# A change to a kernel

A Trainium2 kernel in raw Bass. Each change is traced through the code before it is run; then its result is given, and at the end why.

## The inputs

From the reference program:

~~~python
kernel_name = 'mk_gnn_resnorm_d2_gnn_r16_554ca6'
~~~

The reference program's inputs, by name, type and shape:

~~~text
x: float32 [6250, 256]
src: int32 [100000]
dst: int32 [100000]
edge_type_3: int32 [100000]
node_type_4: int32 [6250]
L0_gnn_W: float32 [256, 256]
L1_gnn_W_Q: float32 [3, 4, 8, 32, 32]
L1_gnn_W_K: float32 [3, 4, 8, 32, 32]
L1_gnn_W_V: float32 [3, 4, 8, 32, 32]
L1_gnn_W_E: float32 [3, 3, 8, 32, 32]
L1_gnn_mu: float32 [3, 8, 3]
L1_gnn_Wo: float32 [3, 256, 256]
L1_gnn_bo: float32 [3, 256]
L1_gnn_ln1_g: float32 [3, 256]
L1_gnn_ln1_b: float32 [3, 256]
L1_gnn_ln2_g: float32 [3, 256]
L1_gnn_ln2_b: float32 [3, 256]
L1_gnn_w1: float32 [3, 256, 1024]
L1_gnn_b1: float32 [3, 1024]
L1_gnn_w2: float32 [3, 1024, 256]
L1_gnn_b2: float32 [3, 256]
L1_gnn_out_g: float32 [256]
L1_gnn_out_b: float32 [256]
~~~

## The kernel

This version passes the check below. Parts that the changes do not touch are left out, as marked.

~~~python
import concourse.bass as bass
from concourse import mybir
from contextlib import ExitStack
F32 = mybir.dt.float32
I32 = mybir.dt.int32
BF16 = mybir.dt.bfloat16
ALU = mybir.AluOpType
ACT = mybir.ActivationFunctionType
AX = mybir.AxisListType
PE_ENGINE = mybir.EngineType.PE
DVE_ENGINE = mybir.EngineType.DVE
P = 128
N, E, D = 6250, 100000, 256
LAYERS, HEADS, HD = 3, 8, 32
NODE_TYPES, EDGE_TYPES = 4, 3
HIDDEN = 4 * D
WINDOWS = 50
# ... lines 18 to 22 left out
BLOCK = 8
# ... lines 24 to 33 left out
EPS = 1e-5
# ... lines 35 to 37 left out
UROW = D + HEADS
# ... lines 39 to 44 left out
def need(eng, sem, value):
    if isinstance(value, int) and value <= 0:
        return
    eng.wait_ge(sem, value)
def need_apart(eng, sem, value):
    if isinstance(value, int) and value <= 0:
        return
    eng.wait_ge(sem, value)
    eng.nop(nofuse=True)
# ... lines 54 to 58 left out
    _, words = nc.values_load_multi_w_load_instructions(
        row[0:1, bass.ds(start, count)], [engine],
        skip_runtime_bounds_check_because="windows are clamped to 0..WINDOWS-1 where they are computed")
    return words
RSQRT_SIGNALS = 11
SEED = 0x5F3759DF
def reciprocal_sqrt(v, value, root, bits, half, done, count):
    at = [count]
# ... lines 67 to 72 left out
    for _ in range(3):
# ... lines 74 to 88 left out
        turned = ctx.enter_context(nc.semaphore("const_turned"))
# ... lines 90 to 92 left out
            def _(sp):
                sp.wait_ge(cleared, 1)
                sp.dma_start(type_rows[0:whole, :],
                             g.node_type[0:whole * P].rearrange("(w p) -> w p", p=P)).then_inc(loaded, 16)
                sp.dma_start(type_rows[whole:whole + 1, 0:N - whole * P],
                             g.node_type[whole * P:N].rearrange("(w p) -> w p", w=1)).then_inc(loaded, 16)
            @block.tensor
            def _(t):
                t.wait_ge(made, 6)
                t.wait_ge(masks, 3)
                t.transpose(g.ps[:, 0, 0:WINDOWS], type_rows_f[:], g.ident[0:WINDOWS, 0:WINDOWS]).then_inc(turned, 1)
# ... lines 104 to 139 left out
        def sb(name, shape, dt=F32):
            return ctx.enter_context(nc.sbuf_tensor(name, shape, dt))
        def sem(name):
            s = ctx.enter_context(nc.semaphore(name))
            sems.append(s)
            return s
# ... lines 146 to 166 left out
        loaded, pad_set, vec, turned, columned, hot_ready, hot_used = (
            sem("ix_loaded"), sem("ix_pad"), sem("ix_vec"), sem("ix_turned"), sem("ix_columned"),
            sem("ix_hot"), sem("ix_hot_used"))
        parted, counted, deg_ready, diag_ready, spread, pick_ready, picked, evac, stored, idx_ready = (
            sem("ix_parted"), sem("ix_counted"), sem("ix_deg"), sem("ix_diag"), sem("ix_spread"),
            sem("ix_pick"), sem("ix_picked"), sem("ix_evac"), sem("ix_stored"), sem("ix_idx"))
        ps = g.ps
# ... lines 174 to 367 left out
def block_records(nc, g):
    QUAD = 4
    TURNS = BLOCKS // QUAD
    with ExitStack() as ctx:
        def sb(name, shape, dt=F32):
            return ctx.enter_context(nc.sbuf_tensor(name, shape, dt))
        def sem(name):
            s = ctx.enter_context(nc.semaphore(name))
            sems.append(s)
            return s
# ... lines 378 to 384 left out
        keyed, turned, copied, ends_ready, crossed, vec, rec_ready, stored, rec_free = (
            sem("br_keyed"), sem("br_turned"), sem("br_copied"), sem("br_ends"), sem("br_crossed"),
            sem("br_vec"), sem("br_rec"), sem("br_stored"), sem("br_free"))
        with nc.Block() as block:
            @block.sync
            def _(sp):
                sp.sem_inc(rec_free, 1)
                with sp.Fori(0, TURNS) as i:
                    sp.wait_ge(rec_ready, i + 1)
                    sp.dma_start(g.rec_d[bass.ds(QUAD * i, QUAD)].rearrange("b p r -> p b r"), rec[:]).then_inc(stored, 16)
                    sp.wait_ge(stored, 16 * i + 16)
                    sp.sem_inc(rec_free, 1)
# ... lines 397 to 408 left out
            def _(act):
                with act.Fori(0, TURNS) as i:
                    act.wait_ge(turned, i + 1)
                    act.copy(kt[:], g.ps[:, 0, :].rearrange("p (q e) -> p q e", q=QUAD)).then_inc(copied, 1)
# ... lines 413 to 461 left out
def gcn_edges(nc, g):
    with ExitStack() as ctx:
        def sb(name, shape, dt=F32):
            return ctx.enter_context(nc.sbuf_tensor(name, shape, dt))
        def sem(name):
            s = ctx.enter_context(nc.semaphore(name))
            sems.append(s)
            return s
        sems = []
        rows = sb("gc_rows", [P, 2 * RING, D])
# ... lines 472 to 478 left out
        dist_ready, hot_ready, summed, added = sem("gc_dist_ready"), sem("gc_hot_ready"), sem("gc_summed"), sem("gc_added")
# ... lines 480 to 558 left out
def scale_nodes(nc, g):
    with ExitStack() as ctx:
        x = ctx.enter_context(nc.sbuf_tensor("sn_x", [P, 2, D], F32))
        xs = ctx.enter_context(nc.sbuf_tensor("sn_xs", [P, 2, D], F32))
        loaded = [ctx.enter_context(nc.semaphore(f"sn_loaded{b}")) for b in range(2)]
        stored = [ctx.enter_context(nc.semaphore(f"sn_stored{b}")) for b in range(2)]
        scaled = ctx.enter_context(nc.semaphore("sn_scaled"))
        TURNS = WINDOWS // 2
        with nc.Block() as block:
            @block.sync
            def _(sp):
                def load(i):
                    for b in range(2):
                        need(sp, scaled, 2 * i + b - 1)
                        sp.dma_start(x[:, b, :], g.x_d[bass.ds(P * (2 * i + b), P), :]).then_inc(loaded[b], 16)
                load(0)
                with sp.Fori(1, TURNS) as i:
                    load(i)
            @block.vector
            def _(v):
                def scale(i):
                    for b in range(2):
                        factor = g.dis[:, bass.ds(2 * i + b, 1)]
                        v.wait_ge(loaded[b], 16 * i + 16)
                        need(v, stored[b], 16 * i)
                        v.tensor_scalar(xs[:, b, :], x[:, b, :], factor, None,
                                        ALU.mult).then_inc(scaled, 1)
                scale(0)
                with v.Fori(1, TURNS) as i:
                    scale(i)
            @block.scalar
            def _(act):
                def store(i):
                    for b in range(2):
                        act.wait_ge(scaled, 2 * i + b + 1)
                        act.dma_start(g.xs_d[bass.ds(P * (2 * i + b), P), :], xs[:, b, :]).then_inc(stored[b], 16)
                store(0)
                with act.Fori(1, TURNS) as i:
                    store(i)
# ... lines 598 to 603 stand in the diff
            return ctx.enter_context(nc.sbuf_tensor(name, shape, dt))
        def sem(name):
            s = ctx.enter_context(nc.semaphore(name))
            sems.append(s)
# ... lines 608 to 716 stand in the diff
        def sb(name, shape, dt=F32):
            return ctx.enter_context(nc.sbuf_tensor(name, shape, dt))
        def sem(name):
            s = ctx.enter_context(nc.semaphore(name))
            sems.append(s)
            return s
        sems = []
        wk = sb("pj_wk", [P, HEADS, HD])
        wkt = sb("pj_wkt", [HD, HEADS, P])
# ... lines 726 to 733 left out
        w_in, kt_turned, kt_copied, w_mixed, mu_scaled, w_ready = (
            sem("pj_w_in"), sem("pj_kt_turned"), sem("pj_kt_copied"), sem("pj_w_mixed"), sem("pj_mu_scaled"),
            sem("pj_w_ready"))
        x_in = [sem(f"pj_x_in{b}") for b in range(2)]
        stored = [sem(f"pj_stored{b}") for b in range(2)]
        masked, turned, copied, mixed, out_v, out_k, out_q = (
            sem("pj_masked"), sem("pj_turned"), sem("pj_copied"), sem("pj_mixed"), sem("pj_out_v"), sem("pj_out_k"),
            sem("pj_out_q"))
        TURNS = WINDOWS // 2
        ps = g.ps
# ... lines 744 to 758 left out
                def store(i):
                    for b in range(2):
                        n = 2 * i + b
                        sp.wait_ge(out_k, n + 1)
                        rows = g.tab_d[:, bass.ds(P * n, P), :].rearrange("t p c -> p t c")
                        sp.dma_start(rows[:, :, 0:D], ks[:, b].rearrange("p t h e -> p t (h e)")).then_inc(stored[b], 16)
                        sp.dma_start(rows[:, :, D:ROW],
                                     vs[:, b].rearrange("p h e -> p (h e)")[:, None, :]
                                     .to_broadcast([P, EDGE_TYPES, D])).then_inc(stored[b], 16)
# ... lines 768 to 783 left out
                def turn(n, b):
                    t.wait_ge(masked, n + 1)
                    need(t, copied, n)
                    for h in range(HEADS):
                        tr = t.transpose(ps[:, h // 4, (h % 4) * P:(h % 4 + 1) * P],
                                         xm[:, b, h].rearrange("p t d -> p (t d)"), g.ident[:])
                    tr.then_inc(turned, 1)
                def mix(n, b):
                    t.wait_ge(copied, n + 1)
                    need(t, out_v, 3 * (n - 1))
                    need(t, out_k, n - 1)
                    for k, heads in enumerate(BANK_HEADS):
                        for h in heads:
                            mm = t.matmul(bank(b, k)[:, h - heads[0]], xmt[:, b, h, :], w[:, h], start=True, stop=True)
                    mm.then_inc(mixed, 1)
# ... lines 799 to 810 left out
                def load(i, b):
                    need(act, masked, 2 * i + b - 1)
                    act.dma_start(x[:, b, :], g.x_d[bass.ds(P * (2 * i + b), P), :]).then_inc(x_in[b], 16)
# ... lines 814 to 817 left out
                def copy(n, b):
                    act.wait_ge(turned, n + 1)
                    need(act, mixed, n - 1)
                    act.copy(xmt[:, b].rearrange("p (k h) n -> p k (h n)", k=2), ps[:, 0:2, :]).then_inc(copied, 1)
# ... lines 822 to 832 left out
                def turn(i, more=True):
                    copy(2 * i, 0)
                    if more:
                        load(i + 1, 0)
                    out(i - 1, 1)
                    copy(2 * i + 1, 1)
                    if more:
                        load(i + 1, 1)
                    out(i, 0)
# ... lines 842 to 894 left out
SOFT_TURN, SOFT_CROSS, SOFT_OUT, SOFT_RESCALE = 2, 3, 4, 7
def attention_edges(nc, g, layer):
    with ExitStack() as ctx:
        def sb(name, shape, dt=F32):
            return ctx.enter_context(nc.sbuf_tensor(name, shape, dt))
        def sem(name):
            s = ctx.enter_context(nc.semaphore(name))
            sems.append(s)
            return s
# ... lines 904 to 922 left out
        fade = sb("at_fade", [P, 2, HEADS])
# ... lines 924 to 926 left out
        before = PASS_LANDED * (layer + 1)
        (dist_ready, hot_ready, turned, copied, q_ready, multiplied, scored, weighed, summed, added) = (
            sem("at_dist_ready"), sem("at_hot_ready"), sem("at_turned"), sem("at_copied"), sem("at_q_ready"),
            sem("at_multiplied"), sem("at_scored"), sem("at_weighed"), sem("at_summed"), sem("at_added"))
        (scores_turned, soft, ends_ready, crossed, less_ready, less_turned, faded, weights_ready, rescaled) = (
            sem("at_scores_turned"), sem("at_soft"), sem("at_ends_ready"), sem("at_crossed"),
            sem("at_less_ready"), sem("at_less_turned"), sem("at_faded"),
            sem("at_weights_ready"), sem("at_rescaled"))
        ps = g.ps
        TURN_BANK, Q_BANK, SUM_BANK, SOFT_BANK = 0, 2, 4, 6
# ... lines 937 to 945 left out
        def soft_block(i, k, stage):
            if k % BLOCK != stage:
                return None
            b = 2 * i + k // BLOCK - 1
            if isinstance(b, int) and not 0 <= b < BLOCKS:
                return None
            return b, (k // BLOCK - 1) % 2
        with nc.Block() as block:
# ... lines 954 to 1011 left out
                def turn(i):
                    steps(i, lambda k, at: emit(k, at, i))
# ... lines 1014 to 1061 left out
                def turn(i):
                    windows = []
                    steps(i, lambda k, at: emit(k, at, i, windows))
# ... lines 1065 to 1069 left out
            def _(v):
                def emit(k, at, i, windows):
# ... lines 1072 to 1088 left out
                    if weigh_now:
# ... lines 1090 to 1093 left out
                        values = kv[:, 2 * slot:2 * slot + 2, D:ROW].rearrange("p j (h e) -> p j h e", h=HEADS)
# ... lines 1095 to 1097 left out
                    if maxima:
                        b, par = maxima
                        v.wait_ge(scores_turned, b + 1)
                        v.wait_ge(rec_in[par], 8 * (b - par) + 16)
                        need(v, crossed, b)
                        v.tensor_tensor(ends[:, CROSS - 1:CROSS], g.tile_hot[:, TILES - 1:TILES],
                                        ends_max[:, 1 - par, 1:2], ALU.mult)
                        v.tensor_scalar(floor[:], ps[:, SOFT_BANK + par, SCORES_T], FLOOR, None, ALU.max).then_inc(soft, 1)
                    if across:
# ... lines 1107 to 1112 stand in the diff
                        v.wait_ge(multiplied, n + 1)
                        if u == 0:
                            need(v, scores_turned, 2 * turn + par - 1)
                        v.tensor_reduce(score[:, par, 2 * u:2 * u + 2, :],
                                        kv[:, 2 * slot:2 * slot + 2, 0:D].rearrange("p j (h e) -> p j h e", h=HEADS),
                                        AX.X, ALU.add).then_inc(scored, 1)
                    if k == 0:
                        windows.extend(load_words(nc, g.window_rows[0:1, g.shifts.index(LAG_ADD)], DVE_ENGINE, RING * i, RING))
                    if maxima:
                        b, par = maxima
                        v.wait_ge(soft, 8 * b + 2)
                        v.tensor_tensor_scan(run[:], rec[:, par, REC_PEN:REC_PEN + P], floor[:], 0.0, ALU.add,
                                             ALU.max).then_inc(soft, 1)
                    if across:
                        b, par = across
                        v.wait_ge(soft, 8 * b + 6)
                        v.tensor_tensor(fall[:], ps[:, SOFT_BANK + par, P + CROSS - 1:P + CROSS], ends_max[:, par, 0:1],
                                        ALU.subtract).then_inc(soft, 1)
# ... lines 1131 to 1144 stand in the diff
                        keep = g.keep[:, bass.ds(n, 1)]
                        v.wait_ge(summed, n + 1)
                        need(v, added, n)
                        if slot % BLOCK == 0:
                            v.wait_ge(rescaled, 2 * turn + slot // BLOCK + 1)
                        v.scalar_tensor_tensor(out=rows, in0=rows, scalar=keep,
                                               in1=ps[:, SUM_BANK + slot % 2, 0:UROW], op0=ALU.mult, op1=ALU.add).then_inc(added, 1)
                    if maxima:
                        b, par = maxima
# ... lines 1154 to 1161 left out
                    if across:
                        b, par = across
# ... lines 1164 to 1171 left out
                        v.tensor_tensor(less[:], ps[:, SOFT_BANK + par, SCORES_T], top_all[:], ALU.subtract).then_inc(less_ready, 1)
                def turn(i):
                    windows = []
                    steps(i, lambda k, at: emit(k, at, i, windows))
                v.memset(ends_max[:], 0.0).then_inc(soft, 1)
                v.wait_ge(soft, 1)
                turn(0)
                with v.Fori(1, ROUNDS) as i:
# ... lines 1180 to 1212 stand in the diff
            return ctx.enter_context(nc.sbuf_tensor(name, shape, dt))
        def sem(name):
            s = ctx.enter_context(nc.semaphore(name))
            sems.append(s)
            return s
# ... lines 1218 to 1224 left out
        rows = sb("an_rows", [P, 6, D])
# ... lines 1226 to 1229 left out
        at = sb("an_at", [P, 2, 2, P])
        xb = sb("an_xb", [P, 2, 2, D])
        y = sb("an_y", [P, 2, D])
        yn = sb("an_yn", [P, 2, D])
        yg = sb("an_yg", [P, 2, D])
        zn = sb("an_zn", [P, 2, D])
        zg = sb("an_zg", [P, 2, D])
        scratch = NormTiles(sb, "an")
        x1 = sb("an_x1", [P, 2, 2, D])
        x1b = sb("an_x1b", [P, 2, 2, D])
# ... lines 1240 to 1242 left out
        w_in = sem("an_w_in")
        x_in = [sem(f"an_x_in{b}") for b in range(2)]
        stored = [sem(f"an_stored{b}") for b in range(2)]
        (b1_turned, b1_copied, shared, averaged, a_turned, a_copied, attended, vec1, x1_ready, x1_turned, x1_copied,
         hidden, activated, fed, vec2, normed, x_biased, x1_biased, gained) = (
            sem("an_b1_turned"), sem("an_b1_copied"), sem("an_shared"), sem("an_averaged"), sem("an_a_turned"),
# ... lines 1249 to 1271 stand in the diff
                sp.dma_start(wo[:], g.wo[bass.ds(layer, 1)].rearrange("a (c k) n -> k (a c) n", c=2)).then_inc(w_in, 16)
                for k, dram in enumerate((g.bo, g.ln1_g, g.ln1_b, g.b2, g.ln2_g, g.ln2_b)):
                    sp.dma_start(rows[:, k, :], dram[bass.ds(layer, 1), :].to_broadcast([P, D])).then_inc(w_in, 16)
                sp.dma_start(b1_row[:], g.b1[bass.ds(layer, 1)].rearrange("a (c k) -> (a c) k", c=HC)).then_inc(w_in, 16)
                sp.dma_start(w1[:], g.w1[bass.ds(layer, 1)].rearrange("a (c k) n -> k (a c) n", c=2)).then_inc(w_in, 16)
                sp.dma_start(w2[:], g.w2[bass.ds(layer, 1)].rearrange("a (c k) n -> k (a c) n", c=HC)).then_inc(w_in, 16)
                def emit(n, b, i):
                    if real(n):
                        need(sp, x_biased, n - 1)
                        sp.dma_start(x[:, b], g.x_d[bass.ds(2 * P * n, 2 * P), :].rearrange("(a p) c -> p a c", a=2)).then_inc(x_in[b], 16)
                    if real(n - 2):
# ... lines 1283 to 1289 stand in the diff
            def _(t):
                t.wait_ge(w_in, 16 * 10)
                t.transpose(ps[:, 2, 0:HC], b1_row[:], g.ident[0:HC, 0:HC]).then_inc(b1_turned, 1)
                t.wait_ge(b1_copied, 1)
                def emit(n, b, i):
                    if real(n):
                        t.wait_ge(averaged, n + 1)
                        need(t, a_copied, n)
                        for q in range(4):
                            tr = t.transpose(ps[:, 0, q * P:(q + 1) * P], a[:, b, q // 2, (q % 2) * P:(q % 2 + 1) * P], g.ident[:])
                        tr.then_inc(a_turned, 1)
                    if real(n - 2):
                        t.wait_ge(activated, HC * (n - 1))
                        need(t, vec2, CHAIN2 * (n - 3) + 1)
                        for w in range(2):
                            for c in range(HC):
                                mm = t.matmul(ps[:, 7, w * D:(w + 1) * D], ht[:, c, w * P:(w + 1) * P], w2[:, c, :],
                                              start=c == 0, stop=c == HC - 1)
                        mm.then_inc(fed, 1)
                    if real(n - 1):
                        t.wait_ge(x1_ready, n)
                        need(t, x1_copied, n - 1)
                        for c in range(2):
                            for w in range(2):
                                q = 2 * c + w
                                tr = t.transpose(ps[:, 2, q * P:(q + 1) * P], x1[:, 1 - b, w, c * P:(c + 1) * P], g.ident[:])
                        tr.then_inc(x1_turned, 1)
                    if real(n):
                        t.wait_ge(a_copied, n + 1)
                        need(t, vec1, CHAIN1 * (n - 1) + 1)
                        for w in range(2):
                            for c in range(2):
                                mm = t.matmul(ps[:, 1, w * D:(w + 1) * D], at[:, w, c, :], wo[:, c, :], start=c == 0, stop=c == 1)
                        mm.then_inc(attended, 1)
                    if real(n - 1):
                        t.wait_ge(x1_copied, n)
                        for f in range(HC):
                            if f % 2 == 0:
                                need(t, activated, HC * (n - 2) + f + 2)
                            for c in range(2):
                                mm = t.matmul(ps[:, 3 + f // 2, (f % 2) * 2 * P:(f % 2 + 1) * 2 * P],
# ... lines 1331 to 1337 stand in the diff
                act.copy(b1[:], ps[:, 2, 0:HC]).then_inc(b1_copied, 1)
                act.wait_ge(b1_copied, 1)
                def emit(n, b, i):
                    if real(n):
                        act.wait_ge(a_turned, n + 1)
                        need(act, attended, n)
                        act.copy(at[:].rearrange("p w c n -> p (w c n)"), ps[:, 0, :]).then_inc(a_copied, 1)
                    if real(n - 1):
                        act.wait_ge(x1_turned, n)
                        need(act, hidden, HC * (n - 1))
                        act.copy(x1t[:].rearrange("p c w n -> p (c w n)"), ps[:, 2, :]).then_inc(x1_copied, 1)
                        need(act, fed, n - 1)
                        for f in range(HC):
# ... lines 1351 to 1357 stand in the diff
                def emit(n, b, i):
                    if real(n):
                        pool.wait_ge(x_in[b], 16 * i + 16)
                        need(pool, vec1, CHAIN1 * (n - 2) + 1)
                        nc.gpsimd.tensor_tensor(xb[:, b], x[:, b], both(rows[:, BO]), ALU.add).then_inc(x_biased, 1)
                    if real(n - 2):
                        need(pool, normed, n - 2)
                        pool.wait_ge(vec2, CHAIN2 * (n - 1))
                        nc.gpsimd.tensor_tensor(zg[:], zn[:], both(rows[:, LN2_G]), ALU.mult).then_inc(gained, 1)
                        pool.wait_ge(gained, n - 1)
                        need(pool, stored[b], 16 * (i - 1))
                        nc.gpsimd.tensor_tensor(out[:, b], zg[:], both(rows[:, LN2_B]), ALU.add).then_inc(normed, 1)
# ... lines 1370 to 1376 stand in the diff
                def average(n, b):
                    sums = g.sums[:, bass.ds(2 * UROW * n, 2 * UROW)].rearrange("p (w c) -> p w c", w=2)
                    need(v, a_turned, n - 1)
                    v.tensor_scalar(some[:, b], sums[:, :, D:UROW], SOFT_EPS, None, ALU.add).then_inc(shared, 1)
# ... lines 1381 to 1383 left out
                    v.tensor_tensor(a[:, b].rearrange("p w (h e) -> p w h e", h=HEADS),
                                    sums[:, :, 0:D].rearrange("p w (h e) -> p w h e", h=HEADS),
                                    part[:, b, :, :, None].to_broadcast([P, 2, HEADS, HD]), ALU.mult).then_inc(averaged, 1)
                average(0, 0)
                def emit(n, b, i):
                    if real(n + 1):
                        average(n + 1, 1 - b)
                    if real(n - 2):
                        v.wait_ge(fed, n - 1)
                        v.wait_ge(x1_biased, n - 1)
                        count = CHAIN2 * (n - 2)
                        v.tensor_tensor(y[:], ps[:, 7, :].rearrange("p (w c) -> p w c", w=2), x1b[:, b], ALU.add).then_inc(vec2, 1)
                        v.wait_ge(vec2, count + 1)
                        need(v, gained, n - 2)
                        layer_norm(v, y, scratch, zn, vec2, count + 1)
                    if real(n):
                        v.wait_ge(attended, n + 1)
                        v.wait_ge(x_biased, n + 1)
                        count = CHAIN1 * n
                        v.tensor_tensor(y[:], ps[:, 1, :].rearrange("p (w c) -> p w c", w=2), xb[:, b], ALU.add).then_inc(vec1, 1)
                        v.wait_ge(vec1, count + 1)
                        layer_norm(v, y, scratch, yn, vec1, count + 1)
# ... lines 1406 to 1412 stand in the diff
        def sb(name, shape, dt=F32):
            return ctx.enter_context(nc.sbuf_tensor(name, shape, dt))
        def sem(name):
            s = ctx.enter_context(nc.semaphore(name))
# ... lines 1417 to 1486 stand in the diff
          "L1_gnn_ln2_b", "L1_gnn_w1", "L1_gnn_b1", "L1_gnn_w2", "L1_gnn_b2", "L1_gnn_out_g", "L1_gnn_out_b"]
def gnn_kernel(nc, ins, out):
    g = Shared()
# ... lines 1490 to 1492 left out
    def dram(name, shape, dt=F32):
        return nc.dram_tensor(name, shape, dt, kind="Internal").ap()
    g.x_d = dram("x_state", (NPAD, D))
    g.x1_d = dram("x_first", (NPAD, D))
# ... lines 1497 to 1500 left out
    with ExitStack() as ctx:
        def sb(name, shape, dt=F32):
            return ctx.enter_context(nc.sbuf_tensor(name, shape, dt))
        g.ps = ctx.enter_context(nc.psum_tensor("ps", [P, 8, 512], F32))
        g.ident = sb("ident", [P, P])
        g.iota = sb("iota", [P, P])
        g.ones = sb("ones", [P, P])
        g.zeros = sb("zeros", [P, D])
# ... lines 1509 to 1512 left out
        g.dis = sb("dis", [P, WINDOWS])
# ... lines 1514 to 1516 left out
        g.sums = sb("sums", [P, (WINDOWS + 1) * UROW])
        g.landed = [ctx.enter_context(nc.semaphore(f"landed{k}")) for k in range(RING)]
        constants(nc, g)
        with nc.sbuf_tensor("before", [P, BLOCKS], F32) as g.before, \
# ... lines 1521 to 1548 left out
~~~

## The check

Each version is built for the chip and then run in the instruction-level simulator with its race detector on. The run must end, and the outputs must be finite and agree with the reference within bounds. A version can fail by a data race, a semaphore race, a deadlock, NaN or inf, wrong values, a read of memory that it has not written, or a refusal by the build. The simulator fills memory that was never written with NaN and refuses most reads of bytes that still belong to an earlier tile. The race detector takes semaphore waits and drains, with what follows from them, as order. Queue order serves between TensorE's matmuls and transposes, except in the row-tile case below; on another engine it does not order a compute instruction's write after an earlier compute instruction's read, whatever the distance. It also counts as data races, when nothing orders them, two engines on one PSUM bank and 32-partition quadrant, reads included; two matmuls from different row tiles of one tiling mode into one bank and quadrant; and two Pool instructions in which different Q7 cores both read or both write the same 16 partitions, the cores being counted from each operand's start partition. A wait on an engine's compute instruction covers its earlier compute instructions. Most reads of SBUF or PSUM bytes last written under another tensor's name are refused, padding included.

## Change 1, to the kernel above

~~~diff
--- before.py
+++ after.py
@@ -598,6 +598,49 @@
                 for b in range(2):
                     act.wait_ge(stored[b], 16 * TURNS)
         end_phase(nc, loaded + stored + [scaled])
+class NormTiles:
+    def __init__(self, sb, name):
+        self.stat = sb(name + "_stat", [P, 2, 6])
+        self.mom = sb(name + "_mom", [P, 2, 2])
+        self.var = sb(name + "_var", [P, 2])
+        self.rstd = sb(name + "_rstd", [P, 2])
+        self.bits = sb(name + "_bits", [P, 2], I32)
+        self.half = sb(name + "_half", [P, 2])
+NORM_SIGNALS = 4 + RSQRT_SIGNALS
+def layer_norm(v, y, s, out, done, count):
+    for a in range(2):
+        d = v.bn_stats(s.stat[:, a, :], y[:, a, :])
+    d.then_inc(done, 1)
+    need_apart(v, done, count + 1)
+    for a in range(2):
+        d = v.bn_aggr(s.mom[:, a, :], s.stat[:, a, :])
+    d.then_inc(done, 1)
+    v.wait_ge(done, count + 2)
+    v.tensor_scalar(s.var[:], s.mom[:, :, 1], EPS, None, ALU.add).then_inc(done, 1)
+    v.wait_ge(done, count + 3)
+    reciprocal_sqrt(v, s.var[:], s.rstd[:], s.bits[:], s.half[:], done, count + 3)
+    for a in range(2):
+        d = v.tensor_scalar(out[:, a, :], y[:, a, :], s.mom[:, a, 0:1], s.rstd[:, a:a + 1], ALU.subtract, ALU.mult)
+    d.then_inc(done, 1)
+    v.wait_ge(done, count + NORM_SIGNALS)
+def both(vector):
+    return vector[:, None, :].to_broadcast([P, 2, D])
+STEPS = WINDOWS // 2
+assert STEPS % 2 == 1
+def real(m):
+    return not isinstance(m, int) or 0 <= m < STEPS
+def node_steps(eng, emit):
+    def turn(i):
+        for b in range(2):
+            emit(2 * i + b, b, i)
+    turn(0)
+    turn(1)
+    with eng.Fori(2, STEPS // 2) as i:
+        turn(i)
+    turn(STEPS // 2)
+    turn(STEPS // 2 + 1)
+def two_windows(dram, n):
+    return dram[bass.ds(2 * P * n, 2 * P), :].rearrange("(a p) c -> p a c", a=2)
 def gcn_nodes(nc, g):
     with ExitStack() as ctx:
         def sb(name, shape, dt=F32):
@@ -608,109 +651,80 @@
             return s
         sems = []
         w = sb("gn_w", [P, 2, D])
-        x = sb("gn_x", [P, 2, D])
-        a = sb("gn_a", [P, 2, D])
+        x = sb("gn_x", [P, 2, 2, D])
+        a = sb("gn_a", [P, 2, 2, D])
         at = sb("gn_at", [P, 2, 2, P])
         y = sb("gn_y", [P, 2, D])
-        stat = sb("gn_stat", [P, 2, 6])
-        mom = sb("gn_mom", [P, 2, 2])
-        rstd = sb("gn_rstd", [P, 2, 1])
-        var = sb("gn_var", [P, 1])
-        bits = sb("gn_bits", [P, 1], I32)
-        half = sb("gn_half", [P, 1])
-        out = sb("gn_out", [P, 2, D])
+        scratch = NormTiles(sb, "gn")
+        out = sb("gn_out", [P, 2, 2, D])
         w_in = sem("gn_w_in")
         x_in = [sem(f"gn_x_in{b}") for b in range(2)]
         stored = [sem(f"gn_stored{b}") for b in range(2)]
-        scaled, turned, copied, mixed, vec, normed = (
-            sem("gn_scaled"), sem("gn_turned"), sem("gn_copied"), sem("gn_mixed"), sem("gn_vec"), sem("gn_normed"))
-        TURNS = WINDOWS // 2
+        scaled, turned, copied, mixed, vec = (
+            sem("gn_scaled"), sem("gn_turned"), sem("gn_copied"), sem("gn_mixed"), sem("gn_vec"))
+        VEC = 1 + NORM_SIGNALS
         ps = g.ps
         with nc.Block() as block:
             @block.sync
             def _(sp):
                 sp.dma_start(w[:], g.gcn_w.rearrange("(c k) n -> k c n", c=2)).then_inc(w_in, 16)
-                def load(i):
-                    for b in range(2):
-                        need(sp, normed, 2 * i + b - 1)
-                        sp.dma_start(x[:, b, :], g.x_d[bass.ds(P * (2 * i + b), P), :]).then_inc(x_in[b], 16)
-                load(0)
-                with sp.Fori(1, TURNS) as i:
-                    load(i)
+                def emit(n, b, i):
+                    if real(n):
+                        need(sp, vec, VEC * (n - 2) + 1)
+                        sp.dma_start(x[:, b], two_windows(g.x_d, n)).then_inc(x_in[b], 16)
+                node_steps(sp, emit)
+            @block.gpsimd
+            def _(pool):
+                def emit(n, b, i):
+                    if real(n):
+                        sums = g.sums[:, bass.ds(2 * UROW * n, 2 * UROW)].rearrange("p (w c) -> p w c", w=2)
+                        factor = g.dis[:, bass.ds(2 * n, 2)]
+                        need_apart(pool, turned, n - 1)
+                        nc.gpsimd.tensor_tensor(a[:, b], sums[:, :, 0:D], factor[:, :, None].to_broadcast([P, 2, D]),
+                                                ALU.mult).then_inc(scaled, 1)
+                node_steps(pool, emit)
             @block.tensor
             def _(t):
                 t.wait_ge(w_in, 16)
-                def mix(i):
-                    for b in range(2):
-                        n = 2 * i + b
+                def emit(n, b, i):
+                    if real(n):
                         t.wait_ge(scaled, n + 1)
-                        need(t, copied, n - 1)
-                        for c in range(2):
-                            tr = t.transpose(ps[:, b, c * P:(c + 1) * P], a[:, b, c * P:(c + 1) * P], g.ident[:])
+                        need(t, copied, n)
+                        for q in range(4):
+                            tr = t.transpose(ps[:, 0, q * P:(q + 1) * P], a[:, b, q // 2, (q % 2) * P:(q % 2 + 1) * P], g.ident[:])
                         tr.then_inc(turned, 1)
                         t.wait_ge(copied, n + 1)
-                        need(t, normed, n - 1)
-                        for c in range(2):
-                            mm = t.matmul(ps[:, 2 + b, 0:D], at[:, b, c, :], w[:, c, :], start=c == 0, stop=c == 1)
+                        need(t, vec, VEC * (n - 2) + 1)
+                        for k in range(2):
+                            for c in range(2):
+                                mm = t.matmul(ps[:, 1 + b, k * D:(k + 1) * D], at[:, k, c, :], w[:, c, :], start=c == 0, stop=c == 1)
                         mm.then_inc(mixed, 1)
-                mix(0)
-                with t.Fori(1, TURNS) as i:
-                    mix(i)
+                node_steps(t, emit)
             @block.scalar
             def _(act):
-                def copy(i):
-                    for b in range(2):
-                        n = 2 * i + b
+                def emit(n, b, i):
+                    if real(n):
                         act.wait_ge(turned, n + 1)
-                        need(act, mixed, n - 1)
-                        act.copy(at[:, b], ps[:, b, 0:D].rearrange("p (c n) -> p c n", c=2)).then_inc(copied, 1)
-                        if not (isinstance(n, int) and n == 0):
-                            store(n - 1, 1 - b)
-                def store(n, b):
-                    act.wait_ge(normed, n + 1)
-                    for dram in (g.x_d, g.x1_d):
-                        act.dma_start(dram[bass.ds(P * n, P), :], out[:, b, :]).then_inc(stored[b], 16)
-                copy(0)
-                with act.Fori(1, TURNS) as i:
-                    copy(i)
-                store(WINDOWS - 1, 1)
-                for b in range(2):
-                    act.wait_ge(stored[b], 32 * TURNS)
+                        need(act, mixed, n)
+                        act.copy(at[:].rearrange("p w c n -> p (w c n)"), ps[:, 0, :]).then_inc(copied, 1)
+                    if real(n - 1):
+                        act.wait_ge(vec, VEC * n)
+                        for dram in (g.x_d, g.x1_d):
+                            act.dma_start(two_windows(dram, n - 1), out[:, 1 - b]).then_inc(stored[1 - b], 16)
+                node_steps(act, emit)
+                act.wait_ge(stored[0], 32 * ((STEPS + 1) // 2))
+                act.wait_ge(stored[1], 32 * (STEPS // 2))
             @block.vector
             def _(v):
-                def scale(n, b):
-                    sums, factor = g.sums[:, bass.ds(UROW * n, D)], g.dis[:, bass.ds(n, 1)]
-                    need(v, turned, n - 1)
-                    v.tensor_scalar(a[:, b, :], sums, factor, None,
-                                    ALU.mult).then_inc(scaled, 1)
-                def norm(i, b):
-                    n = 2 * i + b
-                    v.wait_ge(mixed, n + 1)
-                    v.wait_ge(x_in[b], 16 * i + 16)
-                    count = (4 + RSQRT_SIGNALS) * n
-                    v.tensor_tensor(y[:, b, :], ps[:, 2 + b, 0:D], x[:, b, :], ALU.add).then_inc(vec, 1)
-                    v.wait_ge(vec, count + 1)
-                    v.bn_stats(stat[:, b, :], y[:, b, :]).then_inc(vec, 1)
-                    need_apart(v, vec, count + 2)
-                    v.bn_aggr(mom[:, b, :], stat[:, b, :]).then_inc(vec, 1)
-                    v.wait_ge(vec, count + 3)
-                    v.tensor_scalar(var[:], mom[:, b, 1:2], EPS, None, ALU.add).then_inc(vec, 1)
-                    v.wait_ge(vec, count + 4)
-                    reciprocal_sqrt(v, var[:], rstd[:, b, :], bits[:], half[:], vec, count + 4)
-                    need(v, stored[b], 32 * i)
-                    v.tensor_scalar(out[:, b, :], y[:, b, :], mom[:, b, 0:1], rstd[:, b, :], ALU.subtract,
-                                    ALU.mult).then_inc(normed, 1)
-                def turn(i, more=True):
-                    scale(2 * i + 1, 1)
-                    norm(i, 0)
-                    if more:
-                        scale(2 * i + 2, 0)
-                    norm(i, 1)
-                scale(0, 0)
-                turn(0)
-                with v.Fori(1, TURNS - 1) as i:
-                    turn(i)
-                turn(TURNS - 1, more=False)
+                def emit(n, b, i):
+                    if real(n):
+                        v.wait_ge(mixed, n + 1)
+                        v.wait_ge(x_in[b], 16 * i + 16)
+                        v.tensor_tensor(y[:], ps[:, 1 + b, :].rearrange("p (w c) -> p w c", w=2), x[:, b], ALU.add).then_inc(vec, 1)
+                        v.wait_ge(vec, VEC * n + 1)
+                        need(v, stored[b], 32 * i)
+                        layer_norm(v, y, scratch, out[:, b], vec, VEC * n + 1)
+                node_steps(v, emit)
         end_phase(nc, sems)
 def project(nc, g, layer):
     with ExitStack() as ctx:
@@ -1107,6 +1121,14 @@
                         b, par = across
                         v.wait_ge(soft, 8 * b + 5)
                         v.tensor_reduce(ends_max[:, par, :], seen[:], AX.X, ALU.max).then_inc(soft, 1)
+                    if blk := soft_block(i, k, SOFT_RESCALE):
+                        b, par = blk
+                        values = g.sums[:, bass.ds(windows[k - 1] * UROW, D)].rearrange("p (h e) -> p h e", h=HEADS)
+                        weights = g.sums[:, bass.ds(windows[k - 1] * UROW + D, HEADS)]
+                        v.wait_ge(faded, b + 1)
+                        need(v, added, BLOCK * b)
+                        v.tensor_tensor(values, values, fade[:, par, :, None].to_broadcast([P, HEADS, HD]), ALU.mult)
+                        v.tensor_tensor(weights, weights, fade[:, par, :], ALU.mult).then_inc(rescaled, 1)
                     if score_now:
                         n, slot, turn = score_now
                         par, u = divmod(slot, BLOCK)
@@ -1131,14 +1153,6 @@
                         v.scalar_tensor_tensor(out=top_first[:], in0=rec[:, par, REC_FIRST:REC_FIRST + P],
                                                scalar=ends_max[:, par, 0:1], in1=top[:], op0=ALU.add,
                                                op1=ALU.max).then_inc(soft, 1)
-                    if blk := soft_block(i, k, SOFT_RESCALE):
-                        b, par = blk
-                        values = g.sums[:, bass.ds(windows[k - 1] * UROW, D)].rearrange("p (h e) -> p h e", h=HEADS)
-                        weights = g.sums[:, bass.ds(windows[k - 1] * UROW + D, HEADS)]
-                        v.wait_ge(faded, b + 1)
-                        need(v, added, BLOCK * b)
-                        v.tensor_tensor(values, values, fade[:, par, :, None].to_broadcast([P, HEADS, HD]), ALU.mult)
-                        v.tensor_tensor(weights, weights, fade[:, par, :], ALU.mult).then_inc(rescaled, 1)
                     if add_now:
                         n, slot, turn = add_now
                         rows = g.sums[:, bass.ds(windows[k] * UROW, UROW)]
@@ -1180,33 +1194,6 @@
                     turn(i)
                 turn(ROUNDS)
         end_phase(nc, sems)
-class NormTiles:
-    def __init__(self, sb, name):
-        self.stat = sb(name + "_stat", [P, 2, 6])
-        self.mom = sb(name + "_mom", [P, 2, 2])
-        self.var = sb(name + "_var", [P, 2])
-        self.rstd = sb(name + "_rstd", [P, 2])
-        self.bits = sb(name + "_bits", [P, 2], I32)
-        self.half = sb(name + "_half", [P, 2])
-NORM_SIGNALS = 4 + RSQRT_SIGNALS
-def layer_norm(v, y, s, out, done, count):
-    for a in range(2):
-        d = v.bn_stats(s.stat[:, a, :], y[:, a, :])
-    d.then_inc(done, 1)
-    need_apart(v, done, count + 1)
-    for a in range(2):
-        d = v.bn_aggr(s.mom[:, a, :], s.stat[:, a, :])
-    d.then_inc(done, 1)
-    v.wait_ge(done, count + 2)
-    v.tensor_scalar(s.var[:], s.mom[:, :, 1], EPS, None, ALU.add).then_inc(done, 1)
-    v.wait_ge(done, count + 3)
-    reciprocal_sqrt(v, s.var[:], s.rstd[:], s.bits[:], s.half[:], done, count + 3)
-    for a in range(2):
-        d = v.tensor_scalar(out[:, a, :], y[:, a, :], s.mom[:, a, 0:1], s.rstd[:, a:a + 1], ALU.subtract, ALU.mult)
-    d.then_inc(done, 1)
-    v.wait_ge(done, count + NORM_SIGNALS)
-def both(vector):
-    return vector[:, None, :].to_broadcast([P, 2, D])
 def attention_nodes(nc, g, layer):
     with ExitStack() as ctx:
         def sb(name, shape, dt=F32):
@@ -1249,23 +1236,10 @@
             sem("an_a_copied"), sem("an_attended"), sem("an_vec1"), sem("an_x1_ready"), sem("an_x1_turned"),
             sem("an_x1_copied"), sem("an_hidden"), sem("an_activated"), sem("an_fed"), sem("an_vec2"), sem("an_normed"),
             sem("an_x_biased"), sem("an_x1_biased"), sem("an_gained"))
-        STEPS = WINDOWS // 2
         CHAIN1 = 2 + NORM_SIGNALS
         CHAIN2 = 1 + NORM_SIGNALS
         BO, LN1_G, LN1_B, B2, LN2_G, LN2_B = range(6)
         ps = g.ps
-        def turns(eng, emit):
-            def turn(i):
-                for b in range(2):
-                    emit(2 * i + b, b, i)
-            turn(0)
-            turn(1)
-            with eng.Fori(2, STEPS // 2) as i:
-                turn(i)
-            turn(STEPS // 2)
-            turn(STEPS // 2 + 1)
-        def real(m):
-            return not isinstance(m, int) or 0 <= m < STEPS
         with nc.Block() as block:
             @block.sync
             def _(sp):
@@ -1283,7 +1257,7 @@
                         sp.wait_ge(normed, n - 1)
                         sp.dma_start(g.x_d[bass.ds(2 * P * (n - 2), 2 * P), :].rearrange("(a p) c -> p a c", a=2),
                                      out[:, b]).then_inc(stored[b], 16)
-                turns(sp, emit)
+                node_steps(sp, emit)
                 sp.wait_ge(stored[0], 16 * ((STEPS + 1) // 2))
                 sp.wait_ge(stored[1], 16 * (STEPS // 2))
             @block.tensor
@@ -1331,7 +1305,7 @@
                                               w1[:, c, f * P:(f + 1) * P], x1t[:, c].rearrange("p w n -> p (w n)"),
                                               start=c == 0, stop=c == 1)
                             mm.then_inc(hidden, 1)
-                turns(t, emit)
+                node_steps(t, emit)
             @block.scalar
             def _(act):
                 act.wait_ge(b1_turned, 1)
@@ -1351,7 +1325,7 @@
                             act.wait_ge(hidden, HC * (n - 1) + (f | 1) + 1)
                             act.activation(ht[:, f, :], ps[:, 3 + f // 2, (f % 2) * 2 * P:(f % 2 + 1) * 2 * P], ACT.Gelu,
                                            bias=b1[:, f:f + 1]).then_inc(activated, 1)
-                turns(act, emit)
+                node_steps(act, emit)
             @block.gpsimd
             def _(pool):
                 pool.wait_ge(w_in, 16 * 10)
@@ -1370,7 +1344,7 @@
                     if real(n):
                         pool.wait_ge(x1_ready, n + 1)
                         nc.gpsimd.tensor_tensor(x1b[:, b], x1[:, b], both(rows[:, B2]), ALU.add).then_inc(x1_biased, 1)
-                turns(pool, emit)
+                node_steps(pool, emit)
             @block.vector
             def _(v):
                 v.wait_ge(w_in, 16 * 10)
@@ -1406,7 +1380,7 @@
                         v.tensor_tensor(yg[:], yn[:], both(rows[:, LN1_G]), ALU.mult).then_inc(vec1, 1)
                         v.wait_ge(vec1, count + CHAIN1)
                         v.tensor_tensor(x1[:, b], yg[:], both(rows[:, LN1_B]), ALU.add).then_inc(x1_ready, 1)
-                turns(v, emit)
+                node_steps(v, emit)
         end_phase(nc, sems)
 def last_norms(nc, g):
     with ExitStack() as ctx:
@@ -1417,70 +1391,117 @@
             sems.append(s)
             return s
         sems = []
+        LAG = 2
         rows = sb("ln_rows", [P, 2, D])
         x = sb("ln_x", [P, 2, 2, D])
         x1 = sb("ln_x1", [P, 2, 2, D])
         yn = sb("ln_yn", [P, 2, D])
         yg = sb("ln_yg", [P, 2, D])
-        yb = sb("ln_yb", [P, 2, D])
-        z = sb("ln_z", [P, 2, D])
-        scratch = NormTiles(sb, "ln")
+        x1b = sb("ln_x1b", [P, 2, D])
+        z = sb("ln_z", [P, 2, 2, D])
+        stat = sb("ln_stat", [P, 4, 6])
+        mom = sb("ln_mom", [P, 4, 2])
+        var = sb("ln_var", [P, 4])
+        bits = sb("ln_bits", [P, 4], I32)
+        half = sb("ln_half", [P, 4])
+        rstd = sb("ln_rstd", [P, 2, 4])
+        shift = sb("ln_shift", [P, 2, 4])
         out = sb("ln_out", [P, 2, 2, D])
-        w_in, vec = sem("ln_w_in"), sem("ln_vec")
+        w_in, vec, normed, gained, shifted, summed, final = (
+            sem("ln_w_in"), sem("ln_vec"), sem("ln_normed"), sem("ln_gained"), sem("ln_shifted"), sem("ln_summed"),
+            sem("ln_final"))
         x_in = [sem(f"ln_x_in{b}") for b in range(2)]
+        x1_in = [sem(f"ln_x1_in{b}") for b in range(2)]
         stored = [sem(f"ln_stored{b}") for b in range(2)]
-        STEPS = WINDOWS // 2
-        VEC = 2 * NORM_SIGNALS + 3
+        VEC = 4 + RSQRT_SIGNALS
         left = N - 2 * P * (STEPS - 1)
         assert left <= P
+        def alive(n):
+            return not isinstance(n, int) or n < STEPS + LAG
         with nc.Block() as block:
             @block.sync
             def _(sp):
                 sp.dma_start(rows[:, 0, :], g.out_g.rearrange("(a d) -> a d", a=1).to_broadcast([P, D])).then_inc(w_in, 16)
                 sp.dma_start(rows[:, 1, :], g.out_b.rearrange("(a d) -> a d", a=1).to_broadcast([P, D])).then_inc(w_in, 16)
-                def load(n, b):
-                    need(sp, vec, VEC * (n - 1))
-                    for dram, dest in ((g.x_d, x), (g.x1_d, x1)):
-                        sp.dma_start(dest[:, b], dram[bass.ds(2 * P * n, 2 * P), :].rearrange("(a p) c -> p a c", a=2)).then_inc(x_in[b], 16)
-                load(0, 0)
-                load(1, 1)
-                with sp.Fori(1, STEPS // 2) as i:
-                    load(2 * i, 0)
-                    load(2 * i + 1, 1)
-                load(STEPS - 1, 0)
+                def emit(n, b, i):
+                    if real(n):
+                        need(sp, normed, n - 1)
+                        sp.dma_start(x[:, b], two_windows(g.x_d, n)).then_inc(x_in[b], 16)
+                        need(sp, shifted, n - 1)
+                        sp.dma_start(x1[:, b], two_windows(g.x1_d, n)).then_inc(x1_in[b], 16)
+                node_steps(sp, emit)
+            @block.vector
+            def _(v):
+                for k in range(4):
+                    d = v.bn_stats(stat[:, k, :], g.zeros[:])
+                d.then_inc(vec, 1)
+                v.wait_ge(vec, 1)
+                def emit(n, b, i):
+                    if not alive(n):
+                        return
+                    if real(n):
+                        v.wait_ge(x_in[b], 16 * i + 16)
+                        for k in range(2):
+                            d = v.bn_stats(stat[:, k, :], x[:, b, k, :])
+                    if real(n - LAG):
+                        v.wait_ge(summed, n - LAG + 1)
+                        for k in range(2):
+                            d = v.bn_stats(stat[:, 2 + k, :], z[:, b, k, :])
+                    d.then_inc(vec, 1)
+                    count = VEC * n + 1
+                    need_apart(v, vec, count + 1)
+                    for k in range(4):
+                        d = v.bn_aggr(mom[:, k, :], stat[:, k, :])
+                    d.then_inc(vec, 1)
+                    v.wait_ge(vec, count + 2)
+                    v.tensor_scalar(var[:], mom[:, :, 1], EPS, None, ALU.add).then_inc(vec, 1)
+                    v.wait_ge(vec, count + 3)
+                    need(v, normed, min(n - 1, STEPS) if isinstance(n, int) else n - 1)
+                    need(v, final, n - 1 - LAG)
+                    reciprocal_sqrt(v, var[:], rstd[:, b], bits[:], half[:], vec, count + 3)
+                    v.scalar_tensor_tensor(out=shift[:, b], in0=mom[:, :, 0], scalar=-1.0, in1=rstd[:, b],
+                                           op0=ALU.mult, op1=ALU.mult).then_inc(vec, 1)
+                node_steps(v, emit)
             @block.scalar
             def _(act):
-                with act.Fori(0, STEPS // 2) as i:
-                    for b in range(2):
-                        n = 2 * i + b
-                        act.wait_ge(vec, VEC * n + VEC)
-                        act.dma_start(g.out[bass.ds(2 * P * n, 2 * P), :].rearrange("(a p) c -> p a c", a=2),
-                                      out[:, b]).then_inc(stored[b], 16)
-                act.wait_ge(vec, VEC * STEPS)
-                act.dma_start(g.out[N - left:N, :], out[0:left, 0, 0, :]).then_inc(stored[0], 16)
+                def emit(n, b, i):
+                    if not alive(n):
+                        return
+                    act.wait_ge(vec, VEC * (n + 1) + 1)
+                    if real(n):
+                        need(act, gained, n)
+                        for k in range(2):
+                            d = act.activation(yn[:, k, :], x[:, b, k, :], ACT.Identity, bias=shift[:, b, k:k + 1],
+                                               scale=rstd[:, b, k:k + 1])
+                        d.then_inc(normed, 1)
+                    if real(n - LAG):
+                        need(act, stored[b], 16 * (i - 1))
+                        for k in range(2):
+                            d = act.activation(out[:, b, k, :], z[:, b, k, :], ACT.Identity, bias=shift[:, b, 2 + k:3 + k],
+                                               scale=rstd[:, b, 2 + k:3 + k])
+                        d.then_inc(final, 1)
+                        act.wait_ge(final, n - LAG + 1)
+                        if isinstance(n, int) and n - LAG == STEPS - 1:
+                            act.dma_start(g.out[N - left:N, :], out[0:left, b, 0, :]).then_inc(stored[b], 16)
+                        else:
+                            act.dma_start(two_windows(g.out, n - LAG), out[:, b]).then_inc(stored[b], 16)
+                node_steps(act, emit)
                 act.wait_ge(stored[0], 16 * ((STEPS + 1) // 2))
                 act.wait_ge(stored[1], 16 * (STEPS // 2))
-            @block.vector
-            def _(v):
-                v.wait_ge(w_in, 32)
-                def norm(i, b):
-                    count = VEC * (2 * i + b)
-                    v.wait_ge(x_in[b], 32 * i + 32)
-                    layer_norm(v, x[:, b], scratch, yn, vec, count)
-                    v.tensor_tensor(yg[:], yn[:], both(rows[:, 0]), ALU.mult).then_inc(vec, 1)
-                    v.wait_ge(vec, count + NORM_SIGNALS + 1)
-                    v.tensor_tensor(yb[:], yg[:], both(rows[:, 1]), ALU.add).then_inc(vec, 1)
-                    v.wait_ge(vec, count + NORM_SIGNALS + 2)
-                    v.tensor_tensor(z[:], yb[:], x1[:, b], ALU.add).then_inc(vec, 1)
-                    v.wait_ge(vec, count + NORM_SIGNALS + 3)
-                    need(v, stored[b], 16 * i)
-                    layer_norm(v, z, scratch, out[:, b], vec, count + NORM_SIGNALS + 3)
-                norm(0, 0)
-                norm(0, 1)
-                with v.Fori(1, STEPS // 2) as i:
-                    norm(i, 0)
-                    norm(i, 1)
-                norm(STEPS // 2, 0)
+            @block.gpsimd
+            def _(pool):
+                pool.wait_ge(w_in, 32)
+                def emit(n, b, i):
+                    if real(n):
+                        pool.wait_ge(x1_in[b], 16 * i + 16)
+                        need(pool, summed, n)
+                        nc.gpsimd.tensor_tensor(x1b[:], x1[:, b], both(rows[:, 1]), ALU.add).then_inc(shifted, 1)
+                        pool.wait_ge(normed, n + 1)
+                        nc.gpsimd.tensor_tensor(yg[:], yn[:], both(rows[:, 0]), ALU.mult).then_inc(gained, 1)
+                        pool.wait_ge(shifted, n + 1)
+                        pool.wait_ge(gained, n + 1)
+                        nc.gpsimd.tensor_tensor(z[:, b], yg[:], x1b[:], ALU.add).then_inc(summed, 1)
+                node_steps(pool, emit)
         end_phase(nc, sems)
 INPUTS = ["x", "src", "dst", "edge_type_3", "node_type_4", "L0_gnn_W", "L1_gnn_W_Q", "L1_gnn_W_K", "L1_gnn_W_V",
           "L1_gnn_W_E", "L1_gnn_mu", "L1_gnn_Wo", "L1_gnn_bo", "L1_gnn_ln1_g", "L1_gnn_ln1_b", "L1_gnn_ln2_g",
~~~

### Trace

1. Hunks in order.
 - `NormTiles`, `layer_norm`, `both` move up. `STEPS`, `real`, `node_steps` and `two_windows` become module level.
 - `gcn_nodes` takes two windows per step: `x`, `a`, `out` become [P,2,2,D], scaling moves to Pool, PSUM banks 0, 1, 2 are used, and `normed` goes.
 - `attention_edges`: the rescale block moves ahead of the score block on VectorE.
 - `attention_nodes`: `turns` becomes `node_steps`.
 - `last_norms`: a pipeline over five engines with `LAG = 2`, with `z`, `rstd`, `shift`, `out` in two slots, `yn`, `yg`, `x1b` in one, and new semaphores.

2. `node_steps`: STEPS = 25. Turns 0 and 1 give n = 0..3, the loop i = 2..11 gives n = 4..23, and turns 12 and 13 give n = 24..27. `real` passes 0..24 for integers; in the loop n and n-2 are always in range. `attention_nodes` had the identical body under `turns`, so its trips are unchanged.

3. `gcn_nodes` counts. `layer_norm` signals 1+1+1+11+1 = 15 = `NORM_SIGNALS`, and the add gives one more, so VEC = 16. The load of n waits `VEC * (n - 2) + 1`: n = 2 waits 1, the add that read slot 0 for n = 0. Pool waits `turned` n-1 before rewriting `a[:, b]`, last transposed at n-2. Each x slot has one load in flight per semaphore.

4. Banks in `gcn_nodes`: four transposes fill bank 0 (4 x 128 fp32 = 2 KiB) after `need(t, copied, n)`. The matmuls write bank 1+b after the add of n-2. Window k = 0 finishes both c matmuls before k = 1 starts, so the second start clears bits that no later accumulation needs. Could ACT overwrite `at` early? `need(act, mixed, n)` closes that.

5. `gcn_nodes` stores: at n, ACT waits `VEC * n` and stores `out[:, 1 - b]` for n-1; at n = 25 it waits 400 and stores slot 0, holding step 24. VectorE waits `stored[b]` at 32*i before refilling. Final waits are 32*13 and 32*12, matching 13 even and 12 odd steps. SBUF operands on Pool are legal, and `g.sums` at n = 24 ends at 50*UROW.

6. The rescale move: it runs at k = 7 and 15, after the `windows` load at k = 0, so `windows[k - 1]` exists. Its waits on `faded` and `added` travel with it, and no add lies in the crossed code. Could waiting on `faded` before the score of that step block a producer? The ACT lines producing `faded` are left out, so that is not decided here; `less_ready` comes from the earlier `across` stage.

7. `last_norms`, VectorE: the zeros pass sets all four `stat` rows and vec = 1. Each step then signals 1+1+1+11+1 = 15 = VEC, and count = 15n + 1. `mom` is rewritten only after `need_apart(v, vec, count + 1)`, which covers the previous `shift` read. Steps 25 and 26 take only the z half; 27 returns through `alive`. `d` is always bound, since either n or n-2 is real.

8. `rstd[:, b]` and `shift[:, b]` at n: ACT last read them at n-2. That step raised `normed` to n-1 and `final` to n-3, and VectorE waits exactly `n - 1` (capped at 25) and `n - 1 - LAG`. At n = 26 those are 25 and 23, both reached by ACT step 24. Ordered.

9. ACT operands: `activation` with [P,1] bias and scale is legal; the Trainium skill's ScalarE page allows per-partition pointers for both. x*rstd + (-mean*rstd) is the intended norm. `yn` waits `gained` n, so Pool has finished with it.
 `x` reload waits `normed` n-1, which follows the bn_stats through vec. `x1` reload waits `shifted` n-1. `out[:, b]` waits 16*(i-1), the stores already made from that slot. Step 26 writes 106 rows from slot 0.

10. `z` has two slots. Who last reads slot b before Pool writes it at n? The contents are z(n-2), which both VectorE and ACT read at step n, because LAG is 2. For n = 2, slot 0: VectorE runs bn_stats on `z[:, 0]`, vec reaches 46, and ACT passes `VEC * (n + 1) + 1` = 46.
 ACT then issues `yn` from x, raising `normed` to 3, and only afterwards `act.activation(out[:, b, k, :], z[:, b, k, :], ...)` on z(0), raising `final` to 1.

11. Pool at n = 2 waits `x1_in[0]` 32, `summed` 2, `normed` 3, `shifted` 3 and `gained` 3, then runs `nc.gpsimd.tensor_tensor(z[:, b], yg[:], x1b[:], ALU.add)`. `normed` = 3 covers VectorE's bn_stats of z(0), through vec. Does it cover ACT's read of z(0)? No: that read comes after the activation signalling `normed`, and a wait on an instruction covers only earlier ones.
 `gained` and `shifted` are Pool's own. The x1 load waits `shifted`, and `summed` 2 belongs to step 1. None waits on `final`.

12. Is there a reverse order, the write after the read by any other chain? The next `final` wait is VectorE's at n = 4 (`final` >= 1), after the Pool write of step 2 in need. So ACT reading `z[:, 0]` and Pool writing `z[:, 0]` are unordered at n = 2, and the same recurs at every n from 2 to 24. The output could also receive z(2) under the scale of z(0), but the detector sees the missing order in any timing.

13. Other Pool pairs: `x1b` is rewritten after `summed` n, and `yg` is rewritten after that same wait, so both are closed. No deadlock shows: ACT's `final` work depends only on earlier stores and vec.

14. Forecast: `gcn_nodes` should run clean and the moved rescale looks harmless. The certain fault on every schedule is in `last_norms`: Pool's write of `z[:, b]` against ACT's final read of that slot, first at n = 2. A data race is expected.

Verdict before the run: it fails with a data race (chance of passing: 4 in 100).

### Result

The version failed with a data race.

~~~text
RaceCondition: Single-core race (core 0)
WRITE(ln_z) without proper synchronization with prior op READ(ln_z) which is Activation instruction #8718, but this WRITE is only synchronized with Activation instructions through #8717.
Prior Instruction I-8892 : ACT Activation out=[dt.float32@ln_out_set:[[1024, 128], [1, 256]]] in=[dt.float32@ln_z_set:[[1024, 128], [1, 256]], dt.float32@ln_shift_set+2:[[8, 128], [1, 1]], dt.float32@ln_rstd_set+2:[[8, 128], [1, 1]], 0] func=ActivationFunctionType.Identity 
Current Instruction I-9011 :  PL TensorTensor wait:S[ln_gained]>=3 out=[dt.float32@ln_z_set:[[1024, 128], [1, 512]]] in=[dt.float32@ln_yg_set:[[512, 128], [1, 512]], dt.float32@ln_x1b_set:[[512, 128], [1, 512]]] op=AluOpType.add  update:S[ln_summed]++1
~~~

## Trying a fix

Steps 10 to 12 found it: Pool's I-9011, at `ln_gained` 3 and so n = 2, rewrites `ln_z` slot 0 against ACT's I-8892. ACT #8717, the last covered, fits the activation raising `normed`. Pool needs `final` at n - 1 before that write; no other reuse printed shows the slip.

~~~diff
--- before.py
+++ after.py
@@ -1499,4 +1499,5 @@
                         pool.wait_ge(normed, n + 1)
                         nc.gpsimd.tensor_tensor(yg[:], yn[:], both(rows[:, 0]), ALU.mult).then_inc(gained, 1)
+                        need(pool, final, n - 1)
                         pool.wait_ge(shifted, n + 1)
                         pool.wait_ge(gained, n + 1)
~~~

ACT raises `final` to n - 1 at step n, after both reads of z(n - 2), so the wait orders Pool's write behind them. At n = 0 and 1 `need` skips it. ACT's final work at n needs only vec, fed by `summed` n - 1, and earlier stores, so no cycle arises. Pool already waits for the same ACT step through `normed`. The remaining risk is a later fault, hidden until now, in the tail steps. Chance of passing: 92 in 100.

The patched version passed the check.

The run confirms the cause: with Pool waiting on `final`, the tail steps also ran clean; no chip run was made. It cures the fault and gives up the overlap of Pool's `z` add with that step's final activations. Issuing ACT's `final` pair before `yn` would be another place (not run). In the forecast of this try, "needs only vec, fed by `summed` n - 1, and earlier stores" is false: up to n = 24, `need(act, gained, n)` precedes it. The moved rescale was not tested alone.

## Why change 1 failed

The deciding rule, stated with the check, is that a wait on an engine's compute instruction covers its earlier compute instructions; it does not cover later ones. Before the change, VectorE alone read and wrote `z`, ordered by `vec`.

On a chip (not run) the order is missing too: the Trainium skill's architecture page says that engines run in parallel and that unsynchronised access to shared memory is a real hazard.

The trace in hindsight. The forecast was right, and by the right cause. Steps 10 and 11 decided it, and both hold.

Three steps are false. Step 1 calls `last_norms` a pipeline over five engines; its block uses four, `sync`, `vector`, `scalar` and `gpsimd`, and TensorE has no part in it, which does not touch the verdict. Step 12 calls VectorE's wait at n = 4 the next on `final`; ACT itself waits for `final` 1 at n = 2, before its store, but Pool's write of that step stands behind nothing that follows that wait. Step 13 says ACT's `final` work "depends only on earlier stores and vec"; for n from 2 to 24 it also stands behind `need(act, gained, n)`. Pool raises that count at step n-1, so no cycle follows, and the patched version, which adds a wait on `final`, ran to its end.

Step 6 left `faded` open because its lines are not printed; the patched version keeps that move, so the check raises no objection to it.

To carry over. When a pipeline hands one buffer slot to several engines, list every reader of the slot and check that the next writer is ordered, by a wait, a drain or a chain of them, after each one's last read. A signal from an earlier instruction of the same engine and step does not cover a later read.
